# Rescheduling the tensor-engine stream of a graph-attention layer: score and value placement in the head-pair steps, and the interleave of the output projection with the last pair's attention

A Trainium2 kernel in raw Bass, reviewed for correctness before it was run.

## The reference

~~~python
import numpy as np
import jax
import jax.numpy as jnp
def _softmax(x, axis=-1):
    return jax.nn.softmax(x, axis=axis)
def _gelu(x):
    return jax.nn.gelu(x, approximate=True)
def _silu(x):
    return jax.nn.silu(x)
def _sigmoid(x):
    return jax.nn.sigmoid(x)
def _layernorm(x, axis=-1, eps=1e-05):
    m = jnp.mean(x, axis=axis, keepdims=True)
    v = jnp.var(x, axis=axis, keepdims=True)
    return (x - m) / jnp.sqrt(v + eps)
def _scatter_add(tgt, idx, src, axis=0):
    return tgt.at[idx].add(src)
def _segment_sum(src, seg, n):
    return jax.ops.segment_sum(src, seg, n)
kernel_name = 'mk_gnn_resnorm_d1_gnn_r8_9e3543'
def setup_inputs(seed: int=0):
    np.random.seed(seed)
    _w = jnp.asarray
    def _rec_inputs():
        import jax
        import jax.numpy as jnp
        _gk = jax.random.key(seed)
        x = -0.0005963 + 1.001 * jax.random.normal(jax.random.fold_in(_gk, 1), (384, 1024), jnp.float32)
        src = jax.random.randint(jax.random.fold_in(_gk, 2), (6144,), 0, 384, jnp.int32)
        dst = jax.random.randint(jax.random.fold_in(_gk, 3), (6144,), 0, 384, jnp.int32)
        _o = jnp.argsort(dst, stable=True)
        src = src[_o]
        dst = dst[_o]
        edge_type_5 = jax.random.randint(jax.random.fold_in(_gk, 12), (6144,), 0, 5, jnp.int32)
        return (x, src, dst, edge_type_5)
    x, src, dst, edge_type_5 = _rec_inputs()
    def _L0_gnn_setup():
        import jax, jax.numpy as jnp
        import numpy as np
        N = 384
        E = 12288
        IN_F = 1024
        OUT_F = 1024
        H = 16
        D = OUT_F // H
        NUM_ETYPES = 4
        def _build_mask(edge_index, edge_type, edge_type_weights, dtype):
            src, dst = (edge_index[0], edge_index[1])
            w = jax.nn.softplus(edge_type_weights)
            mask = jnp.full((N, N), -jnp.inf, dtype=dtype)
            mask = mask.at[src, dst].set(w[edge_type - 1])
            diag = jnp.diagonal(mask)
            idx = jnp.arange(N)
            mask = mask.at[idx, idx].set(jnp.where(jnp.isneginf(diag), w[3], diag))
            return mask
        key = jax.random.key(seed)
        ks = jax.random.split(key, 20)
        p = lambda k, shape: jax.random.normal(k, shape, dtype=jnp.float32) * 0.02
        return {'x': jax.random.normal(ks[0], (N, IN_F), dtype=jnp.float32), 'edge_index': jax.random.randint(ks[1], (2, E), 0, N), 'edge_type': jax.random.randint(ks[2], (E,), 1, NUM_ETYPES + 1), 'edge_type_weights': jnp.ones((NUM_ETYPES,), jnp.float32) + 0.1 * jax.random.normal(ks[3], (NUM_ETYPES,), dtype=jnp.float32), 'wq': p(ks[4], (OUT_F, IN_F)), 'bq': p(ks[5], (OUT_F,)), 'wk': p(ks[6], (OUT_F, IN_F)), 'bk': p(ks[7], (OUT_F,)), 'wv': p(ks[8], (OUT_F, IN_F)), 'bv': p(ks[9], (OUT_F,)), 'wiq': p(ks[10], (OUT_F, OUT_F)), 'biq': p(ks[11], (OUT_F,)), 'wik': p(ks[12], (OUT_F, OUT_F)), 'bik': p(ks[13], (OUT_F,)), 'wiv': p(ks[14], (OUT_F, OUT_F)), 'biv': p(ks[15], (OUT_F,)), 'wo': p(ks[16], (OUT_F, OUT_F)), 'bo': p(ks[17], (OUT_F,))}
    _L0_gnn_all = _L0_gnn_setup()
    _L0_gnn_in = {k: v for k, v in _L0_gnn_all.items() if k in ('edge_type_weights', 'wq', 'bq', 'wk', 'bk', 'wv', 'bv', 'wiq', 'biq', 'wik', 'bik', 'wiv', 'biv', 'wo', 'bo')}
    del _L0_gnn_all
    return {'x': x, 'src': src, 'dst': dst, 'edge_type_5': edge_type_5, 'L0_gnn_edge_type_weights': _L0_gnn_in['edge_type_weights'], 'L0_gnn_wq': _L0_gnn_in['wq'], 'L0_gnn_bq': _L0_gnn_in['bq'], 'L0_gnn_wk': _L0_gnn_in['wk'], 'L0_gnn_bk': _L0_gnn_in['bk'], 'L0_gnn_wv': _L0_gnn_in['wv'], 'L0_gnn_bv': _L0_gnn_in['bv'], 'L0_gnn_wiq': _L0_gnn_in['wiq'], 'L0_gnn_biq': _L0_gnn_in['biq'], 'L0_gnn_wik': _L0_gnn_in['wik'], 'L0_gnn_bik': _L0_gnn_in['bik'], 'L0_gnn_wiv': _L0_gnn_in['wiv'], 'L0_gnn_biv': _L0_gnn_in['biv'], 'L0_gnn_wo': _L0_gnn_in['wo'], 'L0_gnn_bo': _L0_gnn_in['bo']}
def reference(x, src, dst, edge_type_5, L0_gnn_edge_type_weights, L0_gnn_wq, L0_gnn_bq, L0_gnn_wk, L0_gnn_bk, L0_gnn_wv, L0_gnn_bv, L0_gnn_wiq, L0_gnn_biq, L0_gnn_wik, L0_gnn_bik, L0_gnn_wiv, L0_gnn_biv, L0_gnn_wo, L0_gnn_bo):
    import jax
    import jax.numpy as jnp
    def _L0_gnn_ref(x, edge_index, edge_type, edge_type_weights, wq, bq, wk, bk, wv, bv, wiq, biq, wik, bik, wiv, biv, wo, bo):
        import jax, jax.numpy as jnp
        import numpy as np
        N = 384
        E = 12288
        IN_F = 1024
        OUT_F = 1024
        H = 16
        D = OUT_F // H
        NUM_ETYPES = 4
        def _build_mask(edge_index, edge_type, edge_type_weights, dtype):
            src, dst = (edge_index[0], edge_index[1])
            w = jax.nn.softplus(edge_type_weights)
            mask = jnp.full((N, N), -jnp.inf, dtype=dtype)
            mask = mask.at[src, dst].set(w[edge_type - 1])
            diag = jnp.diagonal(mask)
            idx = jnp.arange(N)
            mask = mask.at[idx, idx].set(jnp.where(jnp.isneginf(diag), w[3], diag))
            return mask
        q = x @ wq.T + bq
        k = x @ wk.T + bk
        v = x @ wv.T + bv
        q2 = (q @ wiq.T + biq).reshape(N, H, D).transpose(1, 0, 2)
        k2 = (k @ wik.T + bik).reshape(N, H, D).transpose(1, 0, 2)
        v2 = (v @ wiv.T + biv).reshape(N, H, D).transpose(1, 0, 2)
        mask = _build_mask(edge_index, edge_type, edge_type_weights, x.dtype)
        scale = 1.0 / np.sqrt(D).astype(np.float32)
        scores = jnp.einsum('hnd,hmd->hnm', q2, k2) * scale + mask[None]
        attn = jax.nn.softmax(scores, axis=-1)
        out = jnp.einsum('hnm,hmd->hnd', attn, v2)
        out = out.transpose(1, 0, 2).reshape(N, OUT_F)
        return out @ wo.T + bo
    edge_index = jnp.stack([src, dst])
    x = _layernorm(x + _L0_gnn_ref(x, edge_index, edge_type_5, L0_gnn_edge_type_weights, L0_gnn_wq, L0_gnn_bq, L0_gnn_wk, L0_gnn_bk, L0_gnn_wv, L0_gnn_bv, L0_gnn_wiq, L0_gnn_biq, L0_gnn_wik, L0_gnn_bik, L0_gnn_wiv, L0_gnn_biv, L0_gnn_wo, L0_gnn_bo), axis=-1)
    return x
_drawn_inputs = setup_inputs
def setup_inputs(seed=0):
    import zlib
    import numpy as np
    out = dict(_drawn_inputs(seed))
    spreads = {}
    factors = {'L0_gnn_edge_type_weights': 28.539,
     'L0_gnn_wq': 5.221,
     'L0_gnn_bq': 8.0,
     'L0_gnn_wk': 5.217,
     'L0_gnn_bk': 64.0,
     'L0_gnn_bv': 7.157,
     'L0_gnn_wiq': 5.218,
     'L0_gnn_biq': 8.0,
     'L0_gnn_wik': 5.209,
     'L0_gnn_bik': 64.0,
     'L0_gnn_biv': 4.508,
     'L0_gnn_bo': 2.875}
    for name, (base, spread) in spreads.items():
        noise = np.random.default_rng([zlib.crc32(name.encode()), seed]).standard_normal(out[name].shape)
        drawn = base * np.exp(spread * noise) if base else spread * noise
        out[name] = jnp.asarray(drawn.astype(out[name].dtype))
    for name, factor in factors.items():
        out[name] = (out[name] * factor).astype(out[name].dtype)
    return out
~~~

## The kernel before

This version passed the check below.

Parts that the change does not touch are left out, as marked.

~~~python
from contextlib import ExitStack
import concourse.bass as bass
import numpy as np
from concourse import mybir
F32 = mybir.dt.float32
F32R = mybir.dt.float32r
BF16 = mybir.dt.bfloat16
FP16 = mybir.dt.float16
I32 = mybir.dt.int32
ACT = mybir.ActivationFunctionType
ALU = mybir.AluOpType
AX_X = mybir.AxisListType.X
ds = bass.ds
P = 128
N = 384
NT = N // P
F = 1024
KT = F // P
HEADS = 16
D = F // HEADS
PAIRS = HEADS // 2
HALF = 512
ETYPES = 4
LN_EPS = 1e-5
E = 6144
CHUNKS = E // P
GC = 8
GROUPS = CHUNKS // GC
GE = GC * P
PACK = 8
DH = N // PACK
RING = 4
L1_TILES = 3 * KT
IV_TILE = L1_TILES
PAIR_TILE = IV_TILE + KT
WO_TILE = PAIR_TILE + 2 * PAIRS
TILES = WO_TILE + KT
LAST_TILES = TILES - RING
SCORE_PLACES = (1, 3, 4)
LEAD = 2
POOL_COLS = 896
FIRST_COLS = 448
WARM_UP = 22
HALVES = (slice(0, HALF), slice(HALF, F))
V2_PIECES = [[(2 * n + h, HALVES[h]) for h in range(2)] for n in range(NT)]
OUT_PIECES = [[(6, HALVES[0]), (7, HALVES[1])], [(0, HALVES[0]), (1, HALVES[1])],
              [(2, HALVES[0]), (3, slice(HALF, F - HALF // 2)), (4, slice(F - HALF // 2, F))]]
NEG = -3.0e38
SCALE = 1.0 / 8.0
BITS = slice(0, DH)
CODES = slice(DH, 2 * DH)
def gnn_layer(nc, x_t, x_rows, weights, bias_cols, bias_rows, edge_weights, edge_cols, edge_rows,
              key_rows, src_rows, out):
    with ExitStack() as ctx:
        def sb(name, shape, dt):
            return ctx.enter_context(nc.sbuf_tensor(name, shape, dt))
        def sem(name):
            return ctx.enter_context(nc.semaphore(name))
        x_hi, x_lo = sb("x_hi", [P, KT, N], F32R), sb("x_lo", [P, KT, N], F32R)
        att_hi, att_lo = x_hi, x_lo
        h_hi, h_lo = sb("h_hi", [P, L1_TILES, N], F32R), sb("h_lo", [P, L1_TILES, N], F32R)
        V0 = 2 * KT
        qk_hi, qk_lo = h_hi[:, V0:V0 + 4, :], h_lo[:, V0:V0 + 4, :]
        pt_hi, pt_lo = h_hi[:, V0 + 4:V0 + 7, :], h_lo[:, V0 + 4:V0 + 7, :]
        w_raw = sb("w_raw", [P, RING, F], F32)
        w_hi, w_lo = sb("w_hi", [P, RING, F], F32R), sb("w_lo", [P, RING, F], F32R)
        v2 = sb("v2", [P, NT, F], F32)
        vp = sb("vp", [P, 2, NT, 6 * D], F32R)
        EVEN_HIGH, EVEN_LOW, ODD_LOW, ODD_HIGH, ZERO, ODD_AGAIN = range(6)
        probs = sb("probs", [P, 2 * NT, N], F32)
        mask = sb("mask", [P, NT, N], F32)
        ident = sb("ident", [P, P], F32)
        res = sb("res", [P, NT, F], F32)
        row = sb("row", [P, F], F32)
        bcol = sb("bcol", [P, L1_TILES + 2 * PAIRS], F32)
        neg_max, row_sum, row_inv = (sb(n, [P, 2 * NT], F32) for n in ("neg_max", "row_sum", "row_inv"))
        stats = sb("stats", [P, NT, 18], F32)
        mean_var = sb("mean_var", [P, NT, 2], F32)
        std = sb("std", [P, NT], F32)
        rstd, shift = sb("rstd", [P, NT], F32), sb("shift", [P, NT], F32)
        v2_flat = v2[:, :, :].rearrange("p a b -> p (a b)")
        h_hi_flat, h_lo_flat = (h[:, :, :].rearrange("p b n -> p (b n)") for h in (h_hi, h_lo))
        def w_part(t, s, cols):
            if isinstance(t, int) and t >= LAST_TILES:
                place = slice((t - LAST_TILES) * F + cols.start, (t - LAST_TILES) * F + cols.stop)
                return h_hi_flat[:, place], h_lo_flat[:, place]
            return w_hi[:, s, cols], w_lo[:, s, cols]
        def x_raw(s):
            return v2_flat[:, 2 * N * s:2 * N * (s + 1)].rearrange("p (k n) -> p k n", k=2)
        v2_16 = v2_flat.bitcast(BF16)
        node_hot = v2_16[:, 0:NT * GE].rearrange("p (t e) -> p t e", t=NT)
        edge_hot = v2_16[:, NT * GE:2 * NT * GE].rearrange("p (c s) -> p c s", c=GC)
        keyb = probs[:, :, :].rearrange("p a b -> p (a b)")[:, 0:2 * GE].rearrange("p (s e) -> p s e", s=2)
        res_flat = res[:, :, :].rearrange("p a b -> p (a b)")
        srcb = res_flat[:, 0:GE].bitcast(FP16).rearrange("p (s e) -> p s e", s=2)
        later = res_flat[:, GE:GE + GE // 2].bitcast(BF16)
        sel, picked = (res_flat[:, GE + GE // 2 + i * N:GE + GE // 2 + (i + 1) * N].rearrange("p (c d) -> p c d", c=GC)
                       for i in range(2))
        ec = sb("ec", [P, 3, CHUNKS], I32)
        er = sb("er", [CHUNKS, 2, P], I32)
        er_key = sb("er_key", [CHUNKS, P], F32)
        er_src = sb("er_src", [CHUNKS, P], FP16)
        src_neg, key = (sb(n, [P, CHUNKS], F32) for n in ("src_neg", "key"))
        dhi, dlo3, bit, one_i, code_i, packed_i = (
            sb(n, [P, CHUNKS], I32) for n in ("dhi", "dlo3", "bit", "one_i", "code_i", "packed_i"))
        dlo = sb("dlo", [P, CHUNKS], I32)
        four = sb("four", [P, CHUNKS], F32)
        bitf, codef = sb("bitf", [P, CHUNKS], F32), sb("codef", [P, CHUNKS], F32)
        iota_i = sb("iota_i", [P, N], I32)
        iota_h = sb("iota_h", [P, N], FP16)
        unread = res_flat[:, 3 * GE - 3 * GE // 4:3 * GE].bitcast(mybir.dt.uint8).rearrange("p (s e) -> p s e", s=3)
        node_i = sb("node_i", [P, NT], I32)
        node_f = sb("node_f", [P, NT], F32)
        mov = sb("mov", [P, GC, 2 * DH], BF16)
        table = sb("table", [P, NT, 2 * DH], F32)
        table_bits = sb("table_bits", [P, NT, DH], BF16)
        n_later = sb("n_later", [P, GC], F32)
        occ_i, hit = sb("occ_i", [P, GC], I32), sb("hit", [P, GC], I32)
        lose, win_bit, win_code = (sb(n, [P, GC], F32) for n in ("lose", "win_bit", "win_code"))
        ew, ew_abs, ew_exp, ew_ln, ew_pos, soft = (
            sb(n, [P, ETYPES], F32) for n in ("ew", "ew_abs", "ew_exp", "ew_ln", "ew_pos", "soft"))
        tab_i = sb("tab_i", [P, NT, DH], I32)
        ident4 = sb("ident4", [P, P], F32)
        diag = picked.rearrange("p c d -> p (c d)").rearrange("p (t n) -> p t n", t=NT)
        att_half = iota_i[:, :].bitcast(F32)
        att_sum = mov[:, :, :].rearrange("p c d -> p (c d)").bitcast(F32)
        field = probs[:, 0:NT, :].bitcast(I32).rearrange("p t (d r) -> p t d r", r=PACK)
        pick1 = probs[:, 0:NT, :]
        codes = probs[:, NT:2 * NT, :]
        bank = [ctx.enter_context(nc.psum_tensor(f"bank{i}", [P, HALF], F32)) for i in range(8)]
        acc = bank[6:8]
        score_bank = [bank[i] for i in (0, 1, 2, 3, 0, 1)]
        pt_bank = [bank[i] for i in (2, 3)]
        out_bank = [bank[i] for i in (4, 5)]
        gather_ps = bank[5][:, 0:GC * DH].rearrange("p (c d) -> p c d", c=GC)
        scatter_ps, last_scatter_ps = (b[:, 0:NT * 2 * DH].rearrange("p (t d) -> p t d", t=NT)
                                       for b in (bank[4], acc[1]))
        def v_pair(a):
            return v2[:, :, ds(a * P, P)].rearrange("p n (h d) -> p n h d", h=2)
        def v_slots(par, first, last):
            step = last - first
            return vp[:, par, :, :].rearrange("p n (z d) -> p n z d", z=6)[:, :, first:last + 1:step, :]
        raw_loaded = [sem(f"raw_loaded{s}") for s in range(RING)]
        x_loaded = [sem(f"x_loaded{s}") for s in range(4)]
        small_loaded = sem("small_loaded")
        edges_loaded = sem("edges_loaded")
        scratch_stored = sem("scratch_stored")
        rows_loaded = sem("rows_loaded")
        res_loaded = sem("res_loaded")
        biv_loaded, bo_loaded = sem("biv_loaded"), sem("bo_loaded")
        x_hi_done, x_lo_done = sem("x_hi_done"), sem("x_lo_done")
        w_hi_done, w_lo_dve, w_lo_pool = sem("w_hi_done"), sem("w_lo_dve"), sem("w_lo_pool")
        tile_done = sem("tile_done")
        acc_hi = sem("acc_hi")
        acc_free = sem("acc_free")
        consts = sem("consts")
        consts_dve = sem("consts_dve")
        edge_prep = sem("edge_prep")
        at_ready, a_ready, mov_ready, table_ready = (
            sem(n) for n in ("at_ready", "a_ready", "mov_ready", "table_ready"))
        gathered, scattered = sem("gathered"), sem("scattered")
        soft_a, soft_b, soft_pos = sem("soft_a"), sem("soft_b"), sem("soft_pos")
        mask_built = sem("mask_built")
        v2_acc, v2_ready = sem("v2_acc"), sem("v2_ready")
        vp_hi_done, vp_done = sem("vp_hi_done"), sem("vp_done")
        scores_seen = sem("scores_seen")
        scores_ready, masked, exp_done, probs_ready = (
            sem(n) for n in ("scores_ready", "masked", "exp_done", "probs_ready"))
        pt_ready, pt_hi_done, pt_lo_done, pv_done = (
            sem(n) for n in ("pt_ready", "pt_hi_done", "pt_lo_done", "pv_done"))
        half_done, sum_done = sem("half_done"), sem("sum_done")
        att_hi_done, att_lo_done = sem("att_hi_done"), sem("att_lo_done")
        res_ready = sem("res_ready")
        y_ready, var_ready, std_ready, rstd_ready, out_act, out_dve = (
            sem(n) for n in ("y_ready", "var_ready", "std_ready", "rstd_ready", "out_act", "out_dve"))
        stored = sem("stored")
        dve_step = sem("dve_step")
        act_step = sem("act_step")
        pool_step = sem("pool_step")
        block = ctx.enter_context(nc.Block())
        @block.sync
        def _(sp):
            def first_tile(s):
                sp.dma_start(w_raw[:, s, :], weights[s, :, :]).then_inc(raw_loaded[s], 16)
            def load_tile(t, s):
                sp.wait_ge(w_hi_done, t - RING + 1)
                sp.wait_ge(w_lo_dve, t - RING + 1)
                sp.wait_ge(w_lo_pool, t - RING + 1)
                sp.dma_start(w_raw[:, s, :], weights[ds(t, 1), :, :].rearrange("a p n -> (a p) n"))\
                  .then_inc(raw_loaded[s], 16)
            def load_rows(g, slot):
                sp.dma_start(keyb[:, slot, :], key_rows[ds(g, 1), :].to_broadcast([P, GE]))\
                  .then_inc(rows_loaded, 16)
                sp.dma_start(srcb[:, slot, :], src_rows[ds(g, 1), :].to_broadcast([P, GE]))\
                  .then_inc(rows_loaded, 16)
            first_tile(0)
            for p in range(4):
                sp.dma_start(x_raw(p), x_t[:, 2 * p:2 * p + 2, :]).then_inc(x_loaded[p], 16)
            first_tile(1)
            sp.dma_start(bcol[:, :], bias_cols).then_inc(small_loaded, 16)
            sp.dma_start(ew[:, :], edge_weights.to_broadcast([P, ETYPES])).then_inc(small_loaded, 16)
            sp.wait_ge(edge_prep, 1)
            sp.dma_start(key_rows.rearrange("g (c e) -> (g c) e", e=P), er_key[:, :]).then_inc(scratch_stored, 16)
            sp.dma_start(src_rows.rearrange("g (c e) -> (g c) e", e=P), er_src[:, :]).then_inc(scratch_stored, 16)
            first_tile(2)
            sp.wait_ge(scratch_stored, 32)
            load_rows(0, 0)
            first_tile(3)
            sp.dma_start(row[:, :], bias_rows[0:1, :].to_broadcast([P, F])).then_inc(biv_loaded, 16)
            with sp.Fori(1, GROUPS) as g:
                sp.wait_ge(rows_loaded, 32 * g)
                sp.wait_ge(mov_ready, g)
                load_rows(g, ds(g % 2, 1))
                for s in range(RING):
                    load_tile(4 * g + s, s)
            with sp.Fori(GROUPS, TILES // RING) as g:
                for s in range(RING):
                    load_tile(4 * g + s, s)
            for n in range(NT):
                for h, half in enumerate(HALVES):
                    if n < NT - 1:
                        sp.wait_ge(out_act, 2 * n + h + 1)
                    else:
                        sp.wait_ge((out_dve, out_act)[h], (1, 2 * n + 1)[h])
                    sp.dma_start(out[n * P:(n + 1) * P, half], res[:, n, half]).then_inc(stored, 16)
            sp.wait_ge(stored, 16 * 2 * NT)
        @block.gpsimd
        def _(pool):
            nc.gpsimd.iota(iota_i[:, :], pattern=[[1, N]], base=0, channel_multiplier=0).then_inc(consts, 1)
            nc.gpsimd.iota(node_i[:, :], pattern=[[P, NT]], base=0, channel_multiplier=1).then_inc(consts, 1)
            nc.gpsimd.memset(later[:, :], 1.0).then_inc(pool_step, 1)
            nc.gpsimd.memset(ident[:, :], 0.0).then_inc(pool_step, 1)
            pool.wait_ge(pool_step, 2)
            nc.gpsimd.affine_select(out=later[:, :], in_=later[:, :], compare_op=ALU.is_gt, fill=0.0, base=0,
                                    pattern=[[1, GE]], channel_multiplier=-1).then_inc(consts, 1)
            nc.gpsimd.affine_select(out=ident[:, :], in_=ident[:, :], compare_op=ALU.not_equal, fill=1.0, base=0,
                                    pattern=[[1, P]], channel_multiplier=-1).then_inc(consts, 1)
            for t in range(LEAD):
                pool.wait_ge(w_hi_done, t + 1)
# ... lines 240 to 262 left out
            def step(j, par):
                t = PAIR_TILE + 2 * j
                s0 = (2 * par + LEAD) % RING
                if not (isinstance(j, int) and j == 0):
                    v_low(j - 1, 1 - par)
                if not (isinstance(j, int) and j < 2):
                    att_low(j - 2)
                low_part(t + LEAD, s0)
# ... lines 271 to 290 left out
        def _(act):
# ... lines 292 to 368 left out
            def step(j, par, first=0):
# ... lines 370 to 372 left out
                raws = (t + LEAD) // RING + 1 if isinstance(j, int) else first
                attend = not (isinstance(j, int) and j < 1)
                split(t + LEAD, s0, raws)
                if attend:
                    if isinstance(j, int) and a == 0:
                        act.wait_ge(v2_ready, 2 * NT)
                        act.dma_start(res[:, :, :], x_rows).then_inc(res_loaded, 16)
                        act.dma_start(row[:, :], bias_rows[1:2, :].to_broadcast([P, F])).then_inc(bo_loaded, 16)
                    v_high(a, 1 - par)
                    if isinstance(j, int) and j < 2:
                        exps(a)
                    else:
# ... lines 385 to 431 left out
        def _(dve):
# ... lines 433 to 550 left out
            STEPS_PER_GROUP = 6 + GC
# ... lines 552 to 604 left out
            def add_halves(a, h):
                dve.wait_ge(half_done, 2 * a + (h + 1))
                if h == 0 and not (isinstance(a, int) and a == 0):
                    dve.wait_ge(att_lo_done, a)
                here = slice(h * D, (h + 1) * D)
# ... lines 610 to 630 left out
            def softmax(a):
                if not (isinstance(a, int) and a == 0):
                    dve.wait_ge(pt_ready, 2 * NT * a)
                mask_scores(a, 0)
                mask_scores(a, 1)
                if not (isinstance(a, int) and a == 0):
                    add_halves(a - 1, 1)
                mask_scores(a, 2)
                mask_scores(a, 3)
                normalise(a, (0, 1))
                mask_scores(a, 4)
                mask_scores(a, 5)
                normalise(a, (2, 3))
                normalise(a, (4,))
                normalise(a, (5,))
            def step(j, par):
                t = PAIR_TILE + 2 * j
                a = j - 1
                s0 = (2 * par + LEAD) % RING
                attend = not (isinstance(j, int) and j < 1)
                low_part(t + LEAD, s0)
                if attend:
                    softmax(a)
                evacuate_pair(L1_TILES + 2 * j, par, 0)
                if attend:
                    pt_low(a, range(2 * NT - 1))
                evacuate_pair(L1_TILES + 1 + 2 * j, par, 1)
                if attend:
                    pt_low(a, range(2 * NT - 1, 2 * NT))
                    add_halves(a, 0)
                low_part(t + LEAD + 1, s0 + 1)
            SOFTMAX_STEPS = 4
            step(0, 0)
            step(1, 1)
            before = steps[0] + steps[1]
            with dve.Fori(1, PAIRS // 2) as jj:
                new_part(2 * SOFTMAX_STEPS * jj + (before - 2 * SOFTMAX_STEPS))
                step(2 * jj, 0)
                step(2 * jj + 1, 1)
                assert steps[1] == 2 * SOFTMAX_STEPS
            new_part(before + 2 * SOFTMAX_STEPS * (PAIRS // 2 - 1))
            a = PAIRS - 1
            low_part(WO_TILE + 2, 2)
            softmax(a)
            low_part(WO_TILE + 3, 3)
            pt_low(a, (0, 1))
            for i in range(RING):
                if i == 2:
                    pt_low(a, (4, 5))
                    add_halves(a, 0)
                if i == 3:
                    add_halves(a, 1)
                low_part(LAST_TILES + i, i)
                if i == 0:
                    pt_low(a, (2, 3))
            dve.wait_ge(res_ready, NT)
            for n in range(NT):
                for i, (b, cols) in enumerate(OUT_PIECES[n]):
                    part = res[:, n, cols]
                    dve.wait_ge(y_ready, 2 * n + i + 1)
                    then_settle(nc.vector.tensor_tensor(part, bank[b][:, 0:cols.stop - cols.start], part, ALU.add))
                    ins = nc.vector.bn_stats(stats[:, n, 6 * i:6 * i + 6], part)
                then_settle(ins)
                nc.vector.bn_aggr(mean_var[:, n, :], stats[:, n, 0:6 * i + 6]).then_inc(var_ready, 1)
                dve.wait_ge(std_ready, n + 1)
                then_settle(nc.vector.reciprocal(rstd[:, n:n + 1], std[:, n:n + 1]))
                nc.vector.scalar_tensor_tensor(out=shift[:, n:n + 1], in0=mean_var[:, n, 0:1], scalar=-1.0,
                                               in1=rstd[:, n:n + 1], op0=ALU.mult, op1=ALU.mult)\
                    .then_inc(rstd_ready, 1)
            left = res[:, n, HALVES[0]]
            nc.vector.tensor_scalar(left, left, mean_var[:, n, 0:1], rstd[:, n:n + 1],
                                    ALU.subtract, ALU.mult).then_inc(out_dve, 1)
        @block.tensor
        def _(pe):
            def tile_ready(t):
                pe.wait_ge(w_lo_dve, t + 1)
                pe.wait_ge(w_lo_pool, t + 1)
            def by_outputs(out_ps, s, k, moving_hi, moving_lo):
                cols = slice(k * P, (k + 1) * P)
                pe.matmul(out_ps, w_hi[:, s, cols], moving_hi, start=(k == 0), stop=False)
                pe.matmul(out_ps, w_hi[:, s, cols], moving_lo, start=False, stop=False)
                return pe.matmul(out_ps, w_lo[:, s, cols], moving_hi, start=False, stop=(k == KT - 1))
            def by_nodes(pieces, t, left_hi, left_lo, start, stop):
                last = []
                for i, (left, which) in enumerate(((left_hi, 0), (left_hi, 1), (left_lo, 0))):
                    for b, cols in pieces:
                        ins = pe.matmul(bank[b][:, 0:cols.stop - cols.start], left,
                                        w_part(t, t % RING, cols)[which],
                                        start=(start and i == 0), stop=(stop and i == 2))
                        if i == 2:
                            last.append(ins)
                return last
            def gather(g):
                pe.wait_ge(table_ready, g)
                pe.wait_ge(at_ready, g)
                for c in range(GC):
                    for t in range(NT):
                        ins = pe.matmul(gather_ps[:, c, :], node_hot[:, t, c * P:(c + 1) * P], table_bits[:, t, :],
                                        start=(t == 0), stop=(t == NT - 1))
                ins.then_inc(gathered, 1)
            def scatter(g, sums):
                pe.wait_ge(a_ready, g)
                pe.wait_ge(mov_ready, g + 1)
                for t in range(NT):
                    for c in range(GC):
                        ins = pe.matmul(sums[:, t, :], edge_hot[:, c, t * P:(t + 1) * P], mov[:, c, :],
                                        start=(c == 0), stop=(c == GC - 1))
                ins.then_inc(scattered, 1)
            pe.wait_ge(consts_dve, 1)
            for i in range(WARM_UP):
                pe.matmul(acc[0][:, 0:P], ident4[:, :], ident4[:, :], start=True, stop=True)
            def group(g, first=False):
                for s in range(RING):
                    t = RING * g + s
                    tile_ready(t)
                    pe.wait_ge(acc_free, t + 1)
                    for k in range(KT):
                        if first and s == 0 and k % 2 == 0:
                            pe.wait_ge(x_lo_done, k // 2 + 1)
                        ins = by_outputs(acc[s % 2][:, 0:N], s, k, x_hi[:, k, :], x_lo[:, k, :])
                    ins.then_inc(tile_done, 1)
                    if s == 0 and not first:
                        scatter(g, scatter_ps)
                    if s == 1 and not first:
                        gather(g)
            group(0, first=True)
            with pe.Fori(1, GROUPS) as g:
                group(g)
            for k in range(KT):
                t = IV_TILE + k
                tile_ready(t)
                if k == 0:
                    pe.wait_ge(acc_free, L1_TILES + 1)
                if k == KT - 1:
                    pe.wait_ge(acc_free, L1_TILES + 2)
                for n in range(NT):
                    if k == 0 and n == 2:
                        pe.wait_ge(mov_ready, GROUPS + 1)
                    cols = slice(n * P, (n + 1) * P)
                    last = by_nodes(V2_PIECES[n], t, h_hi[:, V0 + k, cols], h_lo[:, V0 + k, cols],
                                    k == 0, k == KT - 1)
                    if k == KT - 1:
                        last[0].then_inc(v2_acc, 1)
                        if n < NT - 1:
                            last[1].then_inc(v2_acc, 1)
                last[1].then_inc(tile_done, 1)
                if k == 0:
                    pe.wait_ge(acc_free, L1_TILES + 2)
                    scatter(GROUPS, last_scatter_ps)
            pe.wait_ge(table_ready, GROUPS)
            def scores(a, par, b):
                q = slice(b * P, (b + 1) * P)
                if b == 2:
                    pe.wait_ge(masked, 2 * NT * a + 2)
                for n, (left, right) in enumerate(((qk_hi, qk_hi), (qk_hi, qk_lo), (qk_lo, qk_hi))):
                    for h in range(2):
                        i = 2 * b + h
                        rows = slice(h * D, (h + 1) * D)
                        ins = pe.matmul(score_bank[i][:, 0:N], left[rows, 2 * par, q], right[rows, 2 * par + 1, :],
                                        start=(n == 0), stop=(n == 2))
                        if n == 2:
                            ins.then_inc(scores_ready, 1)
            def transposes(a, g):
                h, m = divmod(g, NT)
                pe.wait_ge(probs_ready, 2 * NT * a + (2 * NT - 1 + h))
                for b in range(NT):
                    ins = pe.transpose(pt_bank[g % 2][:, b * P:(b + 1) * P],
                                       probs[:, 2 * b + h, m * P:(m + 1) * P], ident[:, :])
                ins.then_inc(pt_ready, 1)
            def values(a, par, g):
                h, m = divmod(g, NT)
                if g == 0:
                    pe.wait_ge(vp_done, a + 1)
                if m == 0 and not (isinstance(a, int) and a == 0):
                    pe.wait_ge(sum_done, 2 * a + (h - 1))
                pe.wait_ge(pt_lo_done, 2 * NT * a + (g + 1))
                def product(slots, pt, start=False, stop=False):
                    rows = D * len(slots)
                    return pe.matmul(out_bank[h][0:rows, 0:N], vp[:, par, m, slots.start * D:slots.stop * D],
                                     pt[:, g % 3, :], start=start, stop=stop)
                both = range(ODD_LOW, ODD_HIGH + 1) if h else range(EVEN_HIGH, EVEN_LOW + 1)
                high = range(ZERO, ODD_AGAIN + 1) if h else range(EVEN_HIGH, EVEN_HIGH + 1)
                if m < NT - 1:
                    product(both, pt_hi, start=(m == 0))
                    ins = product(high, pt_lo)
                else:
                    product(high, pt_lo)
                    ins = product(both, pt_hi, stop=True)
                ins.then_inc(pv_done, 1)
            def step(j, par):
                start = isinstance(j, int) and j < 1
                more = not (isinstance(j, int) and j < 2)
                a = j - 1
                t = PAIR_TILE + 2 * j
                for which in range(2):
                    tile_ready(t + which)
                    pe.wait_ge(acc_free, L1_TILES + 2 * j + (which + 1))
                    for k in range(KT):
                        ins = by_outputs(acc[which][:, 0:N], 2 * par + which, k, h_hi[:, which * KT + k, :],
                                         h_lo[:, which * KT + k, :])
                        if k == KT - 1:
                            ins.then_inc(tile_done, 1)
                        if start:
                            continue
                        if which == 0:
                            if more and k == 0:
                                values(a - 1, par, 2 * NT - 2)
                            if more and k == 1:
                                values(a - 1, par, 2 * NT - 1)
                            if k == 1:
                                pe.wait_ge(acc_free, L1_TILES + 2 + 2 * j)
                                if isinstance(a, int) and a == 0:
                                    pe.wait_ge(v2_ready, 2 * NT)
                            if k in SCORE_PLACES:
                                scores(a, 1 - par, SCORE_PLACES.index(k))
                        else:
                            if k >= 4:
                                values(a, 1 - par, k - 4)
                            if k >= 2:
                                transposes(a, k - 2)
            step(0, 0)
            step(1, 1)
            with pe.Fori(1, PAIRS // 2) as jj:
                step(2 * jj, 0)
                step(2 * jj + 1, 1)
            def project(n, k, pieces=slice(None)):
                if n == 0:
                    tile_ready(WO_TILE + k)
                    pe.wait_ge(att_lo_done, k + 1)
                cols = slice(n * P, (n + 1) * P)
                return by_nodes(OUT_PIECES[n][pieces], WO_TILE + k, att_hi[:, k, cols], att_lo[:, k, cols],
                                k == 0, k == KT - 1)
            a = PAIRS - 1
            values(a - 1, 0, 2 * NT - 2)
            values(a - 1, 0, 2 * NT - 1)
            pe.wait_ge(acc_free, L1_TILES + 2 + 2 * PAIRS)
            for k in range(NT):
                scores(a, 1, k)
                project(0, k)
            pe.wait_ge(masked, 2 * NT * PAIRS)
            project(1, 0)
            project(1, 1)
            transposes(a, 0)
            project(1, 2)
            transposes(a, 1)
            project(0, 3)
            for g in range(4):
                values(a, 1, g)
                transposes(a, g + 2)
                project(*((1, 3), (0, 4), (1, 4), (0, 5))[g])
            values(a, 1, 4)
            project(1, 5)
            values(a, 1, 5)
            pe.wait_ge(sum_done, 2 * a + 1)
            project(2, 0)
            project(2, 1)
            project(2, 2)
            for k in range(6, KT):
                last = project(0, k)
            for ins in last:
                ins.then_inc(y_ready, 1)
            for k in range(6, KT):
                last = project(1, k)
            for ins in last:
                ins.then_inc(y_ready, 1)
            for i in range(len(OUT_PIECES[2])):
                for k in range(3, KT):
                    last = project(2, k, slice(i, i + 1))
                last[0].then_inc(y_ready, 1)
_OUT = (N, F)
def kernel(x, src, dst, edge_type_5, L0_gnn_edge_type_weights, L0_gnn_wq, L0_gnn_bq, L0_gnn_wk, L0_gnn_bk,
           L0_gnn_wv, L0_gnn_bv, L0_gnn_wiq, L0_gnn_biq, L0_gnn_wik, L0_gnn_bik, L0_gnn_wiv, L0_gnn_biv,
           L0_gnn_wo, L0_gnn_bo):
    import concourse.bacc as _bacc
    from concourse.bass_utils import run_bass_kernel_spmd as _run
    def by_out(w):
        return np.asarray(w).reshape(KT, P, KT, P).transpose(0, 3, 2, 1).reshape(KT, P, F)
    def by_in(w):
        return np.asarray(w).T.reshape(KT, P, F)
    x = np.asarray(x)
    pairs = np.stack([by_out(L0_gnn_wiq), by_out(L0_gnn_wik)], axis=1).reshape(2 * PAIRS, P, F)
    weights = np.concatenate([by_out(L0_gnn_wq), by_out(L0_gnn_wk), by_out(L0_gnn_wv), by_in(L0_gnn_wiv), pairs,
                              by_in(L0_gnn_wo)])
    flat = [np.asarray(b).reshape(KT, P) for b in (L0_gnn_bq, L0_gnn_bk, L0_gnn_bv)]
    pair_b = np.stack([np.asarray(b).reshape(KT, P) for b in (L0_gnn_biq, L0_gnn_bik)], axis=1).reshape(-1, P)
    edges = np.stack([np.asarray(e) for e in (src, dst, edge_type_5)])
    edges = edges.reshape(3, GROUPS, GC, P)[:, ::-1].reshape(3, CHUNKS, P)
    arrays = {
        "x_t": x.T.reshape(KT, P, N).transpose(1, 0, 2),
        "x_rows": x.reshape(NT, P, F).transpose(1, 0, 2),
        "weights": weights,
        "bias_cols": np.concatenate([*flat, pair_b]).T,
        "bias_rows": np.stack([np.asarray(L0_gnn_biv), np.asarray(L0_gnn_bo)]),
        "edge_weights": np.asarray(L0_gnn_edge_type_weights).reshape(1, ETYPES),
        "edge_cols": edges.transpose(2, 0, 1),
        "edge_rows": edges[:2].transpose(1, 0, 2),
    }
    arrays = {n: np.ascontiguousarray(v) for n, v in arrays.items()}
    nc = _bacc.Bacc("TRN2", target_bir_lowering=False, num_devices=1)
    args = [nc.dram_tensor(n, v.shape, mybir.dt.from_np(v.dtype), kind="ExternalInput").ap()
            for n, v in arrays.items()]
    key_rows = nc.dram_tensor("key_rows", (GROUPS, GE), F32, kind="Internal").ap()
    src_rows = nc.dram_tensor("src_rows", (GROUPS, GE), FP16, kind="Internal").ap()
    out = nc.dram_tensor("out", _OUT, F32, kind="ExternalOutput").ap()
    gnn_layer(nc, *args, key_rows, src_rows, out)
    r = _run(nc, [arrays], core_ids=[0])
    return r.results[0]["out"]
~~~

## The change

The change moves the first block of score matmuls and the previous pair's last two value products one contraction slice later in each head-pair step, so the tensor engine has more independent work before it needs results from the other engines. In the tail it spreads the output-projection matmuls between the last pair's values, scores and transposes. Pieces of the first node block now start earlier and fill the time in which softmax and probability splits are pending. The arithmetic and the operands of every product stay the same.

~~~diff
--- before.py
+++ after.py
@@ -35,9 +35,9 @@
 PAIR_TILE = IV_TILE + KT
 WO_TILE = PAIR_TILE + 2 * PAIRS
 TILES = WO_TILE + KT
 LAST_TILES = TILES - RING
-SCORE_PLACES = (1, 3, 4)
+SCORE_PLACES = (2, 3, 4)
 LEAD = 2
 POOL_COLS = 896
 FIRST_COLS = 448
 WARM_UP = 22
@@ -832,13 +832,13 @@
                             ins.then_inc(tile_done, 1)
                         if start:
                             continue
                         if which == 0:
-                            if more and k == 0:
+                            if more and k == 1:
                                 values(a - 1, par, 2 * NT - 2)
-                            if more and k == 1:
+                            if more and k == 2:
                                 values(a - 1, par, 2 * NT - 1)
-                            if k == 1:
+                            if k == SCORE_PLACES[0]:
                                 pe.wait_ge(acc_free, L1_TILES + 2 + 2 * j)
                                 if isinstance(a, int) and a == 0:
                                     pe.wait_ge(v2_ready, 2 * NT)
                             if k in SCORE_PLACES:
@@ -860,34 +860,37 @@
                 cols = slice(n * P, (n + 1) * P)
                 return by_nodes(OUT_PIECES[n][pieces], WO_TILE + k, att_hi[:, k, cols], att_lo[:, k, cols],
                                 k == 0, k == KT - 1)
             a = PAIRS - 1
+            project(0, 0)
             values(a - 1, 0, 2 * NT - 2)
+            project(0, 1)
             values(a - 1, 0, 2 * NT - 1)
             pe.wait_ge(acc_free, L1_TILES + 2 + 2 * PAIRS)
-            for k in range(NT):
-                scores(a, 1, k)
-                project(0, k)
+            scores(a, 1, 0)
+            project(0, 2)
+            scores(a, 1, 1)
+            scores(a, 1, 2)
+            project(0, 3)
             pe.wait_ge(masked, 2 * NT * PAIRS)
             project(1, 0)
             project(1, 1)
             transposes(a, 0)
             project(1, 2)
             transposes(a, 1)
-            project(0, 3)
+            project(1, 3)
             for g in range(4):
                 values(a, 1, g)
                 transposes(a, g + 2)
-                project(*((1, 3), (0, 4), (1, 4), (0, 5))[g])
+                project(*((0, 4), (1, 4), (0, 5), (1, 5))[g])
             values(a, 1, 4)
-            project(1, 5)
+            project(0, 6)
             values(a, 1, 5)
             pe.wait_ge(sum_done, 2 * a + 1)
             project(2, 0)
             project(2, 1)
             project(2, 2)
-            for k in range(6, KT):
-                last = project(0, k)
+            last = project(0, 7)
             for ins in last:
                 ins.then_inc(y_ready, 1)
             for k in range(6, KT):
                 last = project(1, k)
~~~

## The check

The check is the build for the chip, then a run in the instruction-level simulator with its race detector on. The run must end, and the outputs must be finite and agree with the reference within bounds. The ways it can end:

A. it passes
B. a data race: two accesses to the same memory (SBUF, PSUM or DRAM) that nothing orders, a PSUM bank conflict among them
C. a semaphore race: a wait that different increments can meet, or an increment or clear that is not ordered with a wait and can change what the wait sees
D. deadlock or hang: instructions wait on each other for ever, whether the build finds the cycle, the simulator stops, or the run times out
E. NaN or inf turns up in an output or on the way
F. wrong values: finite, but they differ from the reference by more than the check allows
G. a read of memory that was never written or still holds another tile's data, or an access out of bounds
H. the build refuses the kernel: no space, an operand or instruction that the hardware rules do not allow, or a check of the builder such as low-precision accumulation
I. the chip stops the program with an error

## The review, before the run

**Steps in the loop.** With `SCORE_PLACES = (2, 3, 4)`, slice k=1 runs `values(a-1, par, 4)`. Slice k=2 runs `values(a-1, par, 5)`, then the `acc_free` wait, then `scores(a, 1-par, 0)`. That is the old relative order.
- Scores b=1 write banks 2 and 3, which are also `pt_bank`. The two value products ahead of them have waited for all six `pt_lo_done` counts of the previous pair, so this is safe.
- Scores b=2 reuse banks 0 and 1 behind `masked`. Safe.
- The `acc_free` wait needs only the previous step's evacuations, so no cycle appears.

**Projection counts.** Each k of `project(0, k)` runs once, 0 to 7, with `start` at 0 and `stop` at 7.
- Every `project(1, k)` follows its `project(0, k)`, which carries `tile_ready` and `att_lo_done`.
- `project(2, ·)` still follows the `sum_done` wait. `y_ready` still gets 2+2+3 increments.

**Liveness in the tail.**
- `project(0, 2)` needs Vector's `low_part(WO_TILE + 2, 2)`, which precedes `softmax(7)`.
- `project(0, 3)` needs `low_part(WO_TILE + 3, 3)`, after `softmax(7)`. All three score blocks are issued before it.
- `project(0, 4)` needs `pt_low(7, (0, 1))`, and both transposes are already issued.
- `project(0, 6)` needs tile 54, behind `pt_low(a, (4, 5))` and `add_halves(a, 0)`. Neither needs `values(7, ·, 5)`.
- The Scalar and GpSimd tails are not shown. A small deadlock risk remains if a split there sits behind a transpose.

**Accumulator banks 6 and 7 at the start of the tail: least trust.** `OUT_PIECES[0]` is `[(6, HALVES[0]), (7, HALVES[1])]`, and `acc = bank[6:8]`. These banks hold the last pair's q and k sums when the loop ends.
- The old tail ran `pe.wait_ge(acc_free, L1_TILES + 2 + 2 * PAIRS)` before any projection. That is count 42, all 16 pair tiles evacuated.
- The new tail issues `project(0, 0)` and `project(0, 1)` ahead of that wait.

What else could order `project(0, 0)` after the evacuation of tile 47 (j=7, `which == 1`, bank 7)? That evacuation can begin only after the `tile_done` increment on the k=7 matmul. Every later wait on the tensor queue is therefore a candidate:
- `values(6, ·, 3)` waits for `pt_lo_done` ≥ 40 and `sum_done` ≥ 12. Vector's `pt_low(a, range(2 * NT - 1))` comes before `evacuate_pair(L1_TILES + 1 + 2 * j, par, 1)`, and `add_halves(5, 1)` is inside `softmax(6)`, earlier still. These protect bank 6 but not bank 7.
- `transposes(6, 5)` waits for `probs_ready`, also from `softmax(6)`.
- `tile_ready(48)` needs `w_lo_dve` ≥ 49. For j=7, t + LEAD = 32 + 14 + 2 = 48, so this is `low_part(t + LEAD, s0)`, the first action of Vector's step 7 and ahead of both evacuations. The GpSimd part of tile 48 does not wait for either evacuation.
- `att_lo_done` ≥ 1 concerns pair 0 and was met long ago.

None of these follows the bank 7 read. `project(0, 0)` can write bank 7 with `start=True` while the evacuation still reads it, overwriting the last pair's k sums.

The Trainium skill's PSUM page says a tensor-engine write and another engine's read of one bank and quadrant must be ordered by a semaphore, because the hardware does not arbitrate. Here nothing orders them.

`project(0, 1)` is covered. Tile 49's `low_part(t + LEAD + 1, s0 + 1)` ends Vector's step 7, after the evacuation. `values(6, 0, 5)` is covered too, since its `pt_lo_done` count of 42 comes after the evacuation. Only the first moved projection lost its guard.

**Other classes.** Shapes, dtypes and operand slices are unchanged, so a build refusal is unlikely. Wrong values could follow from the overwrite, but the race detector should report first.

Chances: A 5%, B 87%, C 1%, D 3%, E 0.5%, F 2%, G 0.5%, H 0.5%, I 0.5%.

Forecast: B

## The result

The version failed with a data race.

~~~text
PsumBankConflict: PSUM bank conflict (core 0): Activation READ(bank7) and the earlier PE WRITE(bank7) both use PSUM bank 7, partitions 0-31, and nothing orders them: the earlier instruction is PE instruction #1724 and engine Activation is only synchronized with PE instructions through #1717. Two engines may not access one 2048-byte PSUM bank within the same 32-partition quadrant at the same time, reads included and whether or not their bytes overlap (here partitions 0-127 on PE and 0-127 on Activation): the bank is one single-ported RAM per partition and the hardware does not arbitrate. On trn2 the NEFF runs to completion and NRT reports TRAINIUM_NC_ERROR_TYPE_PSUM_COLLISION (NRT_EXEC_COMPLETED_WITH_ERR, code 1004), a colliding read can return corrupted data and a colliding Activation or DVE write is mostly dropped; measured for every pairing of a PE write, an Activation read or write and a DVE read or write in one block, clean across quadrants and across banks. Order the two with a semaphore wait, or put them on different banks. (neuron-cc's scheduler fences such pairs, in a pass concourse does not run; Tile serializes the accesses to each PSUM bank.)
Prior Instruction I-2800 :  PE Matmult out=[dt.float32@bank7_set:[[512, 128], [1, 512]]] in=[dt.float32r@w_hi_set+512:[[4096, 128], [1, 512]], dt.float32r@x_hi_set:[[3072, 128], [1, 128]]] start_tensor_calc=True stop_tensor_calc=False tile_size=(128, 128) tile_position=(0, 0) 
Current Instruction I-881 : ACT Activation out=[dt.float32r@h_hi_set+7296:[[9216, 128], [1, 384]]] in=[dt.float32@bank7_set:[[512, 128], [1, 384]], dt.float32@bcol_set:R[Activation_tmp_879][[40, 128], [1, 1]], 1, 0] func=ActivationFunctionType.Identity  update:S[acc_hi]++1
~~~

## The repair

A later version passed the same check. Against the failing version:

~~~diff
--- before.py
+++ after.py
@@ -855,26 +855,30 @@
                 step(2 * jj + 1, 1)
             def project(n, k, pieces=slice(None)):
                 if n == 0:
                     tile_ready(WO_TILE + k)
                     pe.wait_ge(att_lo_done, k + 1)
                 cols = slice(n * P, (n + 1) * P)
                 return by_nodes(OUT_PIECES[n][pieces], WO_TILE + k, att_hi[:, k, cols], att_lo[:, k, cols],
                                 k == 0, k == KT - 1)
             a = PAIRS - 1
-            project(0, 0)
+            left, right = slice(0, 1), slice(1, 2)
+            pe.wait_ge(acc_free, L1_TILES + 1 + 2 * PAIRS)
+            project(0, 0, left)
             values(a - 1, 0, 2 * NT - 2)
-            project(0, 1)
+            project(0, 1, left)
             values(a - 1, 0, 2 * NT - 1)
             pe.wait_ge(acc_free, L1_TILES + 2 + 2 * PAIRS)
             scores(a, 1, 0)
+            project(0, 0, right)
+            project(0, 1, right)
+            scores(a, 1, 1)
             project(0, 2)
-            scores(a, 1, 1)
             scores(a, 1, 2)
             project(0, 3)
             pe.wait_ge(masked, 2 * NT * PAIRS)
             project(1, 0)
             project(1, 1)
             transposes(a, 0)
             project(1, 2)
             transposes(a, 1)
             project(1, 3)
~~~

## Why

**Cause.** The output projection of node block 0 writes banks 6 and 7, by `OUT_PIECES[0]` = `[(6, HALVES[0]), (7, HALVES[1])]`. Those banks are also the accumulators, by `acc = bank[6:8]`. At the loop's end, bank 7 holds the sums of the last pair's `which == 1` tile.

The old tail passed `pe.wait_ge(acc_free, L1_TILES + 2 + 2 * PAIRS)`, count 42, before any projection. The change put `project(0, 0)` and `project(0, 1)` ahead of that line.

**What the tensor engine knew.** The loop asks `acc_free` for `L1_TILES + 2 * j + (which + 1)` before a tile that reuses the bank of two tiles earlier. At j=7, which=1 that is 40, and the wait at `SCORE_PLACES[0]` is also 40 there. By the same numbering, 41 frees the last bank 6 tile and 42 the last bank 7 tile. The tail therefore began with `acc_free` waited for only to 40.

**The tool's numbers.** Count each matmul and transpose as one PE instruction and do not number waits:
- warm-up: 22
- six groups of 96: 576
- scatters and gathers in five groups: 240
- the `IV_TILE` block with its scatter: 168
- pair tiles: 384
- scores: 126
- transposes: 126
- values: 80

The sum is 1722 at the end of step j=7. Then #1723 and #1724 are the first two matmuls of `project(0, 0)`, on bank 6 and bank 7. #1724 matches the printed operands: `w_hi_set+512` and `start_tensor_calc=True`.

After the last `tile_done` matmul come two matmuls of `values` and three of `transposes`. That matmul is therefore #1717, exactly how far Activation was synchronized. Activation had seen the sums finish, and nothing put its read before the next write to bank 7. Its output `h_hi_set+7296` is block 19 of h_hi (7296 / 384), which is `qk_hi[:, 3, :]`, the k half of an odd pair. The tool calls the PE write the earlier of the two.

**Repair.** The cure is splitting the projection by bank: `project(0, 0, right)` now follows the wait for 42. `project(0, 1, right)` has to follow it as well, because it accumulates onto the bank that `project(0, 0, right)` starts. These are real semaphore waits on `acc_free`, the count that releases the banks, so they cure the fault and do not merely quiet the checker. Starting left and right apart is sound, since each piece has its own bank and its own k=0 start.

The added wait for 41 guards the left pieces in bank 6. The message does not complain of bank 6, although #1723 wrote it just before. Whether the wait for 41 was needed is not settled. Moving only the right pieces behind the existing wait may be enough (not run).

The swap of `project(0, 2)` with `scores(a, 1, 1)` has no part in the fault. The new `SCORE_PLACES`, the shifted `values` and the later interleave stay in the repaired version, which passed, so they are not the cause.

**Not settled.** The lines of Scalar and Vector that evacuate the banks are left out, so the exact pair of waits around the reads is inferred from the counts. Whether `project(0, 1)` raced by itself is not shown.

## On a chip

It can go wrong there too: the Trainium skill's PSUM page says a TensorE write and a ScalarE read of one bank and quadrant at the same time raise a collision error, mostly with wrong data for the reader, and the tool message agrees. Even without an exact overlap, the matmul with `start=True` can replace the last pair's k sums before Activation has read them; that rests on the code. No run on a chip is shown.

## The review in hindsight

The forecast and the named place were right. The deciding step was to list every wait on the tensor queue after the last `tile_done` and to ask of each whether it comes after the bank 7 read: "None of these follows the bank 7 read." The split between the two banks also held up: the message names bank 7, and the write it prints is the second matmul of `project(0, 0)`.

One gap is real. The review treated the evacuation as Vector's and traced its order on Vector alone, while the tool names an Activation read. The declared semaphore `acc_hi` and the paired `h_hi` and `h_lo` point to a second reader.

The conclusion holds for that reader too. On Scalar, `split(t + LEAD, s0, raws)` for tile 48 is called early in step 7, so the readiness of tile 48 says nothing about the later read of bank 7.

The statement that `project(0, 1)` is covered was argued through Vector alone, and no run tests it.

## What to carry to other kernels

When matmuls are moved earlier across a wait, list every PSUM bank they write and find the wait that released each bank from the other engines that used it before; a call that writes two banks may need two different counts. Work out the semaphore value already waited for at the new place and the value the bank needs, here 40 against 42. Include every engine that reads or writes the bank, because the PSUM page counts either beside a TensorE write as a collision. If only one bank is late, issue the pieces bank by bank and hold back the late one, with every later product that accumulates onto it.
